# A change to a kernel

A Trainium2 kernel in Tile for eight cores. Each change is traced through the code before it is run; then its result is given, and at the end why.

## The inputs

From the reference program:

~~~python
kernel_name = 'mk_macaron_d1_jaxref_r8_1e8380'
~~~

The reference program's inputs, by name, type and shape, before any split over the cores:

~~~text
L0_attn_x: bfloat16 [32, 256, 128]
L0_attn_in_w1: bfloat16 [512, 128]
L0_attn_conv_w1: bfloat16 [256, 1, 4]
L0_attn_conv_b1: bfloat16 [256]
L0_attn_xp_w1: bfloat16 [40, 256]
L0_attn_dtp_w1: bfloat16 [256, 8]
L0_attn_dtp_b1: bfloat16 [256]
L0_attn_A_log1: bfloat16 [256, 16]
L0_attn_Dvec1: bfloat16 [256]
L0_attn_out_w1: bfloat16 [128, 256]
L0_attn_in_w2: bfloat16 [512, 128]
L0_attn_conv_w2: bfloat16 [256, 1, 4]
L0_attn_conv_b2: bfloat16 [256]
L0_attn_xp_w2: bfloat16 [40, 256]
L0_attn_dtp_w2: bfloat16 [256, 8]
L0_attn_dtp_b2: bfloat16 [256]
L0_attn_A_log2: bfloat16 [256, 16]
L0_attn_Dvec2: bfloat16 [256]
L0_attn_out_w2: bfloat16 [128, 256]
L0_ffn_gate_w: bfloat16 [8, 128]
L0_ffn_wg: bfloat16 [8, 512, 128]
L0_ffn_wu: bfloat16 [8, 512, 128]
L0_ffn_wd: bfloat16 [8, 128, 512]
~~~

## The kernel

This version passes the check below.

~~~python
import numpy as np
from concourse import mybir
import concourse.bass as bass
AF = mybir.ActivationFunctionType
ALU = mybir.AluOpType
AX = mybir.AxisListType
BF = mybir.dt.bfloat16
F32 = mybir.dt.float32
NB, L, H = 4, 256, 128
E, I = 8, 512
DI, NS, K = 256, 16, 4
P = 128
def input_shard_spec():
    return {"L0_attn_x": (("core_a", "core_b", "hbm"), None, None)}
def kernel(tc, ins, outs):
    nc = tc.nc
    V, S, G, T = nc.vector, nc.scalar, nc.gpsimd, nc.tensor
    x_in = ins["L0_attn_x"]
    out = outs[0]
    ident_d = nc.inline_tensor(np.eye(P, dtype=np.float32), name="ident_c")
    anti_d = nc.inline_tensor(np.ascontiguousarray(np.eye(P, dtype=np.float32)[::-1]), name="anti_c")
    from contextlib import ExitStack
    es = ExitStack()
    cp = es.enter_context(tc.sbuf_pool(name="const", bufs=1))
    wp = es.enter_context(tc.sbuf_pool(name="work", bufs=2))
    pp = es.enter_context(tc.psum_pool(name="ps", bufs=2))
    dp = es.enter_context(tc.tile_pool(name="dram", bufs=2, space=bass.MemoryType.DRAM))
    ph = {}
    def psum(shape, dt=F32):
        return pp.tile(shape, dt, name="mm", tag="mm")
    identf = cp.tile([P, P], F32, name="identf")
    antif = cp.tile([P, P], F32, name="antif")
    ident = cp.tile([P, P], BF, name="ident")
    anti = cp.tile([P, P], BF, name="anti")
    nc.sync.dma_start(out=identf[:], in_=ident_d[:, :])
    nc.scalar.dma_start(out=antif[:], in_=anti_d[:, :])
    V.tensor_copy(ident[:], identf[:])
    V.tensor_copy(anti[:], antif[:])
    ebase = cp.tile([P, 4, 8], F32, name="ebase")
    V.memset(ebase[:], float(np.e))
    ones1 = cp.tile([P, 1], F32, name="ones1")
    V.memset(ones1[:], 1.0)
    mhalf = cp.tile([P, 2], F32, name="mhalf")
    V.memset(mhalf[:], -0.5)
    x_sb = []
    for b in range(NB):
        xb = cp.tile([P, 2, H], BF, name=f"xb{b}")
        xf = cp.tile([P, 2, H], F32, name=f"xf{b}")
        nc.sync.dma_start(out=xb[:], in_=x_in[b].rearrange("(p k) h -> p k h", k=2))
        V.tensor_copy(xf[:], xb[:])
        x_sb.append(xf)
    gate_n = cp.tile([E, H], BF, name="gate_n")
    nc.sync.dma_start(out=gate_n[:], in_=ins["L0_ffn_gate_w"][:, :])
    gateT = cp.tile([H, E], BF, name="gateT")
    tp = psum([P, 1024], BF)
    T.transpose(tp[:, :E], gate_n[:], ident[:E, :E])
    V.tensor_copy(gateT[:], tp[:, :E])
    wgT = cp.tile([H, E, I], BF, name="wgT")
    wuT = cp.tile([H, E, I], BF, name="wuT")
    wdT = cp.tile([P, E, 4, H], BF, name="wdT")
    def load_expert(e):
        wgn = ph['w'].tile([P, 4, H], BF, name="wgn", bufs=3)
        wun = ph['w'].tile([P, 4, H], BF, name="wun", bufs=3)
        wdn = ph['w'].tile([H, I], BF, name="wdn", bufs=3)
        nc.sync.dma_start(out=wgn[:], in_=ins["L0_ffn_wg"][e].rearrange("(p c) h -> p c h", c=4))
        nc.scalar.dma_start(out=wun[:], in_=ins["L0_ffn_wu"][e].rearrange("(p c) h -> p c h", c=4))
        nc.sync.dma_start(out=wdn[:], in_=ins["L0_ffn_wd"][e])
        t1 = psum([P, 1024], BF)
        for c in range(4):
            T.transpose(t1[:, c * P:(c + 1) * P], wgn[:, c], ident[:])
        for c in range(4):
            T.transpose(t1[:, 512 + c * P:512 + (c + 1) * P], wun[:, c], ident[:])
        V.tensor_copy(wgT[:, e], t1[:, :512])
        S.copy(wuT[:, e], t1[:, 512:])
        t2 = psum([P, 1024], BF)
        wv = wdn[:].rearrange("h (p c) -> h c p", c=4)
        for c in range(4):
            T.transpose(t2[:, c * P:(c + 1) * P], wv[:, c], ident[:])
        V.tensor_copy(wdT[:, e], t2[:, :512].rearrange("p (c h) -> p c h", c=4))
    M = []
    def load_mamba(s):
        m = {}
        inw = ph['w'].tile([P, 4, H], BF, name="inw")
        nc.sync.dma_start(out=inw[:], in_=ins["L0_attn_in_w" + s].rearrange("(c p) h -> p c h", p=P))
        small = ph['w'].tile([P, 2, 31], BF, name="small")
        for (nm, lo, w) in (("conv_w", 0, 4), ("conv_b", 4, 1), ("dtp_w", 5, 8), ("dtp_b", 13, 1),
                            ("A_log", 14, 16), ("Dvec", 30, 1)):
            a = ins["L0_attn_" + nm + s]
            src = a.rearrange("(c p) -> p c", p=P).unsqueeze(2) if len(a.shape) == 1 else (
                a.rearrange("(c p) o k -> p c (o k)", p=P) if len(a.shape) == 3 else a.rearrange("(c p) k -> p c k", p=P))
            nc.scalar.dma_start(out=small[:, :, lo:lo + w], in_=src, allow_slow_non_contiguous=True)
        smf = cp.tile([P, 2, 31], F32, name="smf" + s)
        V.tensor_copy(smf[:], small[:])
        m["sm"] = smf
        A = cp.tile([P, 2, NS], F32, name="A" + s)
        S.activation(A[:], smf[:, :, 14:30], AF.Exp)
        V.tensor_scalar(A[:], A[:], -1.0, None, ALU.mult)
        m["A"] = A
        xpn = ph['w'].tile([40, DI], BF, name="xpn")
        nc.sync.dma_start(out=xpn[:], in_=ins["L0_attn_xp_w" + s][:, :])
        ouw = ph['w'].tile([P, DI], BF, name="ouw")
        nc.sync.dma_start(out=ouw[:], in_=ins["L0_attn_out_w" + s][:, :])
        cw = ph['w'].tile([P, 2, 4, H], BF, name="cw")
        for h in range(2):
            for k in range(4):
                V.tensor_scalar(cw[:, h, k], inw[:, h], smf[:, h, k:k + 1], None, ALU.mult)
        xiT = cp.tile([H, 2, 4, P], BF, name="xiT" + s)
        t1 = psum([P, 1024], BF)
        for h in range(2):
            for k in range(4):
                T.transpose(t1[:, (h * 4 + k) * P:(h * 4 + k + 1) * P], cw[:, h, k], ident[:])
        S.copy(xiT[:].rearrange("p a b c -> p (a b c)"), t1[:])
        zT = cp.tile([H, 2, P], BF, name="zT" + s)
        outT = cp.tile([P, 2, H], BF, name="outT" + s)
        xpT = cp.tile([P, 2, 40], BF, name="xpT" + s)
        dtT = ph['w'].tile([8, 2, P], BF, name="dtT")
        t2 = psum([P, 1024], BF)
        for h in range(2):
            T.transpose(t2[:, h * P:(h + 1) * P], inw[:, 2 + h], ident[:])
            T.transpose(t2[:, 256 + h * P:256 + (h + 1) * P], ouw[:, h * P:(h + 1) * P], ident[:])
            T.transpose(t2[:, 512 + h * 40:512 + (h + 1) * 40], xpn[:, h * P:(h + 1) * P], ident[:40, :40])
            T.transpose(t2[:8, 640 + h * P:640 + (h + 1) * P], small[:, h, 5:13], ident[:])
        V.tensor_copy(zT[:].rearrange("p a b -> p (a b)"), t2[:, :256])
        V.tensor_copy(outT[:].rearrange("p a b -> p (a b)"), t2[:, 256:512])
        V.tensor_copy(xpT[:].rearrange("p a b -> p (a b)"), t2[:, 512:592])
        V.tensor_copy(dtT[:].rearrange("p a b -> p (a b)"), t2[:8, 640:896])
        t3 = psum([P, 512])
        for h in range(2):
            T.matmul(t3[:, h * 256:(h + 1) * 256], xpn[:8, h * P:(h + 1) * P], dtT[:].rearrange("p a b -> p (a b)"),
                     start=True, stop=True)
        wdt = cp.tile([P, 2, DI], BF, name="wdt" + s)
        V.tensor_copy(wdt[:].rearrange("p a b -> p (a b)"), t3[:])
        dD = cp.tile([P, 2, P], BF, name="dD" + s)
        for h in range(2):
            V.tensor_scalar(dD[:, h], ident[:], smf[:, h, 30:31], None, ALU.mult)
        m.update(xiT=xiT, zT=zT, outT=outT, xpT=xpT, wdt=wdt, dD=dD)
        M.append(m)
    def layernorm(b):
        xf = x_sb[b]
        st = wp.tile([P, 2, 6], F32, name="st", bufs=4)
        mv = wp.tile([P, 2, 2], F32, name="mv", bufs=4)
        rs = wp.tile([P, 2], F32, name="rs", bufs=4)
        xn = wp.tile([P, 2, H], BF, name="xn", bufs=4)
        for k in range(2):
            V.bn_stats(st[:, k], xf[:, k])
            V.bn_aggr(mv[:, k], st[:, k])
        V.tensor_scalar(rs[:], mv[:, :, 1], 1e-5, None, ALU.add)
        G.tensor_tensor(rs[:], rs[:], mhalf[:], ALU.pow)
        for k in range(2):
            V.tensor_scalar(xn[:, k], xf[:, k], mv[:, k, 0:1], rs[:, k:k + 1], ALU.subtract, ALU.mult)
        return xn
    def route(p):
        xnT = wp.tile([H, 4, P], BF, name="xnT", bufs=2)
        tx = psum([P, 1024], BF)
        for i in range(2):
            xn = layernorm(2 * p + i)
            for k in range(2):
                T.transpose(tx[:, (2 * i + k) * P:(2 * i + k + 1) * P], xn[:, k], ident[:])
        S.copy(xnT[:].rearrange("p a b -> p (a b)"), tx[:, :512])
        lg_ps = psum([P, 512])
        for k in range(4):
            T.matmul(lg_ps[:, k * 8:(k + 1) * 8], xnT[:, k], gateT[:], start=True, stop=True)
        sh = [P, 4, 8]
        lg = wp.tile(sh, F32, name="lg")
        V.tensor_copy(lg[:].rearrange("p a b -> p (a b)"), lg_ps[:, :32])
        srt = wp.tile(sh, F32, name="srt")
        for k in range(4):
            V.max(srt[:, k], lg[:, k])
        d = wp.tile(sh, F32, name="d")
        V.tensor_tensor(d[:], lg[:], srt[:, :, 0:1].broadcast_to(sh), ALU.subtract)
        G.tensor_tensor(d[:], ebase[:], d[:], ALU.pow)
        msk = wp.tile(sh, F32, name="msk")
        V.tensor_tensor(msk[:], lg[:], srt[:, :, 1:2].broadcast_to(sh), ALU.is_ge)
        V.tensor_tensor(d[:], d[:], msk[:], ALU.mult)
        sm = wp.tile([P, 4], F32, name="sm")
        V.reduce_sum(sm[:], d[:], axis=AX.X)
        V.tensor_scalar(sm[:], sm[:], 2.0, None, ALU.mult)
        V.reciprocal(sm[:], sm[:])
        w = wp.tile(sh, BF, name="w")
        V.tensor_tensor(w[:], d[:], sm[:].unsqueeze(2).broadcast_to(sh), ALU.mult)
        wt_ps = psum([P, 1024], BF)
        for k in range(4):
            T.transpose(wt_ps[:8, k * P:(k + 1) * P], w[:, k], ident[:])
        wt = wp.tile([8, 512], BF, name="wt")
        V.tensor_copy(wt[:], wt_ps[:8, :512])
        wt_d = dp.tile([8, 512], BF, name="wt_d")
        nc.sync.dma_start(out=wt_d[:], in_=wt[:])
        wrep = ph['w'].tile([P, 8, 512], BF, name="wrep", bufs=1)
        nc.sync.dma_start(out=wrep[:], in_=wt_d[:].unsqueeze(0).broadcast_to([P, 8, 512]))
        xw = ph['w'].tile([H, 8, 512], BF, name="xw", bufs=2)
        xv = xnT[:].rearrange("p a b -> p (a b)")
        V.tensor_tensor(xw[:], wrep[:], xv.unsqueeze(1).broadcast_to([P, 8, 512]), ALU.mult)
        return xv, xw
    def moe(p, mp, rt):
        xv, xw = rt
        acc = mp.tile([P, 4, H], F32, name="acc", bufs=2)
        for e in range(E):
            for ic in range(4):
                g = mp.tile([P, 512], F32, name="g", bufs=2)
                u = mp.tile([P, 512], F32, name="u", bufs=2)
                T.matmul(g[:], wgT[:, e, ic * P:(ic + 1) * P], xv, start=True, stop=True)
                T.matmul(u[:], wuT[:, e, ic * P:(ic + 1) * P], xw[:, e], start=True, stop=True)
                sg = ph['w'].tile([P, 512], BF, name="sg", bufs=3)
                S.activation(sg[:], g[:], AF.Silu)
                hd = ph['w'].tile([P, 512], BF, name="hd", bufs=3)
                V.tensor_tensor(hd[:], sg[:], u[:], ALU.mult)
                for k in range(4):
                    T.matmul(acc[:, k], hd[:, k * P:(k + 1) * P], wdT[:, e, ic],
                             start=(e == 0 and ic == 0 and k == 0), stop=(e == E - 1 and ic == 3),
                             skip_group_check=True)
                yield
        for i in range(2):
            xb = x_sb[2 * p + i]
            V.tensor_tensor(xb[:], xb[:], acc[:, 2 * i:2 * i + 2], ALU.add)
        yield
    D = []
    for r in range(2):
        D.append(dict(
            xc=cp.tile([P, 2, 2, 512], BF, name=f"xc{r}"), sz=cp.tile([P, 2, 2, 512], BF, name=f"sz{r}"),
            dl=cp.tile([P, 2, 2, 512], F32, name=f"dl{r}"), ds=cp.tile([P, 2, 512], F32, name=f"ds{r}"),
            du=cp.tile([P, 2, 2, 512], BF, name=f"du{r}"), cbu=cp.tile([P, 2, 512], BF, name=f"cbu{r}"),
            bc=dp.tile([32, 2, 512], BF, name=f"bc{r}", bufs=1)))
    ones16 = cp.tile([16, P], BF, name="ones16")
    V.memset(ones16[:], 1.0)
    def pre(p):
        c0 = p * 256
        xns = [layernorm(2 * p + i) for i in range(2)]
        yield
        for r in range(2):
            m, d = M[r], D[r]
            sm = m["sm"]
            tx = psum([P, 2, 2, P])
            for i in range(2):
                for k in range(2):
                    T.matmul(tx[:, k, i], xns[i][:, k if r == 0 else 1 - k], ident[:] if r == 0 else anti[:],
                             start=True, stop=True)
            xT = wp.tile([H, 2, 2, 2 + P], BF, name="xT")
            G.memset(xT[:, :, :, 0:2], 0.0)
            S.copy(xT[:, :, :, 2:], tx[:])
            yield
            for h in range(2):
                xc_ps = psum([P, 2, 2, P])
                for q in range(2):
                    for tap in range(4):
                        o = q - 3 + tap
                        T.matmul(xc_ps[:, q], m["xiT"][:, h, tap], xT[:, o % 2, :, 2 + o // 2:2 + o // 2 + P],
                                 start=(tap == 0), stop=(tap == 3))
                S.activation(d["xc"][:, h, :, c0:c0 + 256], xc_ps[:].rearrange("p a b c -> p a (b c)"), AF.Silu,
                             bias=sm[:, h, 4:5])
                z_ps = psum([P, 2, 2, P])
                for q in range(2):
                    T.matmul(z_ps[:, q], m["zT"][:, h], xT[:, q, :, 2:], start=True, stop=True)
                S.activation(d["sz"][:, h, :, c0:c0 + 256], z_ps[:].rearrange("p a b c -> p a (b c)"), AF.Silu)
                yield
            xs = [d["xc"][:, kk, :, c0:c0 + 256] for kk in range(2)]
            bc_ps = psum([P, 2, 256])
            for kk in range(2):
                T.matmul(bc_ps[:32], m["xpT"][:, kk, 8:40], xs[kk], start=(kk == 0), stop=(kk == 1))
            bc = wp.tile([32, 2, 256], BF, name="bc")
            S.copy(bc[:], bc_ps[:32])
            nc.sync.dma_start(out=d["bc"][:, :, c0:c0 + 256], in_=bc[:])
            c_ps = psum([P, 512])
            for kk in range(2):
                T.matmul(c_ps[:16, :256], m["xpT"][:, kk, 24:40], d["xc"][:, kk, 0, c0:c0 + 256],
                         start=(kk == 0), stop=(kk == 1))
            cb = wp.tile([16, 256], BF, name="cb")
            V.tensor_tensor(cb[:], bc[:16, 0], c_ps[:16, :256], ALU.mult)
            yield
            cb_ps = psum([P, 512])
            T.matmul(cb_ps[:, :256], ones16[:], cb[:], start=True, stop=True)
            cbr = wp.tile([P, 256], BF, name="cbr", bufs=4)
            S.copy(cbr[:], cb_ps[:, :256])
            d[f"cbr{p}"] = cbr
            yield
    def gates(p, r):
        c0 = p * 256
        m, d = M[r], D[r]
        sm = m["sm"]
        for h in range(2):
            dl_ps = psum([P, 2, 256])
            for kk in range(2):
                T.matmul(dl_ps[:], m["wdt"][:, kk, h * P:(h + 1) * P], d["xc"][:, kk, :, c0:c0 + 256],
                         start=(kk == 0), stop=(kk == 1))
            lo = wp.tile([P, 2, 256], F32, name="lo")
            V.tensor_scalar(lo[:], dl_ps[:], sm[:, h, 13:14], 30.0, ALU.add, ALU.min)
            S.activation(lo[:], lo[:], AF.Exp)
            S.activation(lo[:], lo[:], AF.Ln, bias=ones1[:])
            dl = d["dl"][:, h, :, c0:c0 + 256]
            V.scalar_tensor_tensor(dl, dl_ps[:], sm[:, h, 13:14], lo[:], ALU.add, ALU.max)
            V.tensor_tensor(d["du"][:, h, :, c0:c0 + 256], dl, d["xc"][:, h, :, c0:c0 + 256], ALU.mult)
            G.tensor_tensor(d["ds"][:, h, c0:c0 + 256], d["dl"][:, h, 0, c0:c0 + 256], d["dl"][:, h, 1, c0:c0 + 256],
                            ALU.add)
            G.tensor_tensor(d["cbu"][:, h, c0:c0 + 256], d["du"][:, h, 0, c0:c0 + 256], d[f"cbr{p}"][:], ALU.mult)
    def core(r, sp):
        m, d = M[r], D[r]
        A = m["A"]
        ygs = []
        for h in range(2):
            y_ps = sp.tile([P, 2, 512], F32, name="y", bufs=1)
            T.matmul(y_ps[:, 0], m["dD"][:, h], d["xc"][:, h, 0], start=True, stop=False)
            T.matmul(y_ps[:, 1], m["dD"][:, h], d["xc"][:, h, 1], start=True, stop=False)
            for q in range(8):
                n0 = 2 * q
                br = ph['w'].tile([P, 2, 2, 512], BF, name="br", bufs=3)
                cr = ph['w'].tile([P, 2, 2, 512], BF, name="cr", bufs=3)
                nc.sync.dma_start(out=br[:], in_=d["bc"][n0:n0 + 2].unsqueeze(0).broadcast_to([P, 2, 2, 512]))
                nc.sync.dma_start(out=cr[:, :, 1], in_=d["bc"][16 + n0:18 + n0, 1].unsqueeze(0).broadcast_to([P, 2, 512]))
                nc.sync.dma_start(out=cr[:, :, 0, 0:511],
                                  in_=d["bc"][16 + n0:18 + n0, 0, 1:512].unsqueeze(0).broadcast_to([P, 2, 511]))
                pd = ph['w'].tile([P, 2, 512], F32, name="pd", bufs=3)
                ao = ph['w'].tile([P, 2, 512], BF, name="ao", bufs=3)
                ae = ph['w'].tile([P, 2, 512], BF, name="ae", bufs=3)
                for n in range(2):
                    sc = A[:, h, n0 + n:n0 + n + 1]
                    S.activation(ao[:, n], d["dl"][:, h, 1], AF.Exp, scale=sc)
                    S.activation(pd[:, n], d["ds"][:, h], AF.Exp, scale=sc)
                    S.activation(ae[:, n, 0:511], d["dl"][:, h, 0, 1:512], AF.Exp, scale=sc)
                G.memset(pd[:].rearrange("p n (b j) -> p n b j", b=NB)[:, :, :, 0:1], 0.0)
                G.memset(ae[:].rearrange("p n (b j) -> p n b j", b=NB)[:, :, :, 127:128], 0.0)
                z = ph['w'].tile([P, 2, 2, 512], BF, name="z", bufs=2)
                V.tensor_tensor(z[:], br[:], d["du"][:, h].unsqueeze(1).broadcast_to([P, 2, 2, 512]), ALU.mult)
                v = ph['w'].tile([P, 2, 512], BF, name="v", bufs=2)
                V.tensor_tensor(v[:], ao[:], z[:, :, 0], ALU.mult)
                db = sp.tile([P, 2, 512], F32, name="db", bufs=2)
                for n in range(2):
                    T.matmul(db[:, n], ident[:], z[:, n, 1], start=True, stop=False)
                    T.matmul(db[:, n], ident[:], v[:, n], start=False, stop=True)
                hs = ph['w'].tile([P, 2, 512], BF, name="hs", bufs=3)
                V.tensor_tensor_scan(hs[:].rearrange("p a b -> p (a b)"), pd[:].rearrange("p a b -> p (a b)"),
                                     db[:].rearrange("p a b -> p (a b)"), 0.0, ALU.mult, ALU.add)
                to = ph['w'].tile([P, 2, 512], BF, name="to", bufs=3)
                t1 = ph['w'].tile([P, 2, 512], BF, name="t1", bufs=2)
                te = ph['w'].tile([P, 2, 512], BF, name="te", bufs=3)
                G.tensor_tensor(to[:], hs[:], cr[:, :, 1], ALU.mult)
                V.tensor_tensor(t1[:], hs[:], ae[:], ALU.mult)
                G.tensor_tensor(te[:, :, 0:511], t1[:, :, 0:511], cr[:, :, 0, 0:511], ALU.mult)
                for n in range(2):
                    last = q == 7 and n == 1
                    T.matmul(y_ps[:, 1], ident[:], to[:, n], start=False, stop=last)
                    T.matmul(y_ps[:, 0, 1:512], ident[:], te[:, n, 0:511], start=False, stop=False, skip_group_check=True)
            T.matmul(y_ps[:, 0], ident[:], d["cbu"][:, h], start=False, stop=True)
            yg = ph['w'].tile([P, 2, 512], BF, name="yg", bufs=3)
            V.tensor_tensor(yg[:], y_ps[:], d["sz"][:, h], ALU.mult)
            ygs.append(yg)
        for p in range(2):
            o_ps = psum([P, 4, H])
            for i in range(2):
                for k in range(2):
                    for h in range(2):
                        c = (2 * p + i) * P
                        T.matmul(o_ps[:, 2 * i + k], ygs[h][:, k, c:c + P], m["outT"][:, h], start=(h == 0), stop=(h == 1))
            for i in range(2):
                xb = x_sb[2 * p + i]
                V.tensor_tensor(xb[:], xb[:], o_ps[:, 2 * i:2 * i + 2], ALU.add)
    def finish(b):
        mine = cp.tile([P, 2 * H], BF, name=f"mine{b}")
        V.tensor_copy(mine[:], x_sb[b][:].rearrange("p a b -> p (a b)"))
        every = ph['w'].tile([P, 8, 2 * H], BF, name="every", bufs=1)
        with tc.collective(replica_groups=[list(range(8))], shared_outs=[every[:]], sems=1) as cc:
            (recv,) = cc.sems
            cc.remote_dma_broadcast_einops(every[:], mine[:], remote_sem=recv, repeat="R p f -> S p R f")
            cc.wait_inc(recv, 16, acquire=[every[:]])
        ov = out.rearrange("(r b) (p k) h -> b p r (k h)", b=NB, k=2)
        nc.sync.dma_start(out=ov[b], in_=every[:])
    def drain(*gens):
        live = list(gens)
        while live:
            for g in list(live):
                try:
                    next(g)
                except StopIteration:
                    live.remove(g)
    with tc.psum_pool(name="moe1", bufs=2) as mp, tc.sbuf_pool(name="moe1s", bufs=2) as ph["w"]:
        rt = [route(0)]
        m0 = moe(0, mp, rt[0])
        for e in range(E):
            load_expert(e)
            for _ in range(4):
                next(m0)
        rt.append(route(1))
        drain(m0)
        load_mamba("1")
        load_mamba("2")
        drain(moe(1, mp, rt[1]), pre(0))
    drain(pre(1))
    with tc.psum_pool(name="ssm", bufs=1, reuse_waits="tile") as sp, tc.sbuf_pool(name="ssms", bufs=2, reuse_waits="tile") as ph["w"]:
        for r in range(2):
            for p in range(2):
                gates(p, r)
        for r in range(2):
            core(r, sp)
    with tc.psum_pool(name="moe2", bufs=2, reuse_waits="tile") as mp, tc.sbuf_pool(name="moe2s", bufs=2, reuse_waits="tile") as ph["w"]:
        for p in range(2):
            drain(moe(p, mp, route(p)))
            for i in range(2):
                finish(2 * p + i)
    es.close()
~~~

## The check

Each version is built for the chip and then run in the instruction-level simulator with its race detector on. The run must end, and the outputs must be finite and agree with the reference within bounds. A version can fail by a data race, a semaphore race, a deadlock, NaN or inf, wrong values, a read of memory that it has not written, or a refusal by the build. The simulator fills memory that was never written with NaN and refuses most reads of bytes that still belong to an earlier tile. Tile gives a tile its slot at its first write; tiles of one tag take their slots in the order in which the code first writes them, while other ready work may be reordered; a deadlock over slots is found when the kernel is built.

## Change 1, to the kernel above

~~~diff
--- before.py
+++ after.py
@@ -36,12 +36,12 @@
     nc.scalar.dma_start(out=antif[:], in_=anti_d[:, :])
     V.tensor_copy(ident[:], identf[:])
     V.tensor_copy(anti[:], antif[:])
-    ebase = cp.tile([P, 4, 8], F32, name="ebase")
-    V.memset(ebase[:], float(np.e))
     ones1 = cp.tile([P, 1], F32, name="ones1")
     V.memset(ones1[:], 1.0)
-    mhalf = cp.tile([P, 2], F32, name="mhalf")
+    mhalf = cp.tile([P, 4], F32, name="mhalf")
     V.memset(mhalf[:], -0.5)
+    sel_d = nc.inline_tensor(np.repeat(np.eye(8, dtype=np.float32)[:, :, None], P, axis=2), name="sel_c")
+    sel = cp.tile([8, 8, P], BF, name="sel")
     x_sb = []
     for b in range(NB):
         xb = cp.tile([P, 2, H], BF, name=f"xb{b}")
@@ -135,27 +135,27 @@
             V.tensor_scalar(dD[:, h], ident[:], smf[:, h, 30:31], None, ALU.mult)
         m.update(xiT=xiT, zT=zT, outT=outT, xpT=xpT, wdt=wdt, dD=dD)
         M.append(m)
-    def layernorm(b):
-        xf = x_sb[b]
-        st = wp.tile([P, 2, 6], F32, name="st", bufs=4)
-        mv = wp.tile([P, 2, 2], F32, name="mv", bufs=4)
-        rs = wp.tile([P, 2], F32, name="rs", bufs=4)
-        xn = wp.tile([P, 2, H], BF, name="xn", bufs=4)
-        for k in range(2):
-            V.bn_stats(st[:, k], xf[:, k])
+    def layernorm(p):
+        st = wp.tile([P, 4, 6], F32, name="st")
+        mv = wp.tile([P, 4, 2], F32, name="mv")
+        rs = wp.tile([P, 4], F32, name="rs")
+        xn = wp.tile([P, 4, H], BF, name="xn", bufs=3)
+        for k in range(4):
+            V.bn_stats(st[:, k], x_sb[2 * p + k // 2][:, k % 2])
+        for k in range(4):
             V.bn_aggr(mv[:, k], st[:, k])
         V.tensor_scalar(rs[:], mv[:, :, 1], 1e-5, None, ALU.add)
         G.tensor_tensor(rs[:], rs[:], mhalf[:], ALU.pow)
-        for k in range(2):
-            V.tensor_scalar(xn[:, k], xf[:, k], mv[:, k, 0:1], rs[:, k:k + 1], ALU.subtract, ALU.mult)
+        for k in range(4):
+            V.tensor_scalar(xn[:, k], x_sb[2 * p + k // 2][:, k % 2], mv[:, k, 0:1], rs[:, k:k + 1],
+                            ALU.subtract, ALU.mult)
         return xn
-    def route(p):
-        xnT = wp.tile([H, 4, P], BF, name="xnT", bufs=2)
+    def route(p, fast):
+        xnT = wp.tile([H, 4, P], BF, name="xnT")
         tx = psum([P, 1024], BF)
-        for i in range(2):
-            xn = layernorm(2 * p + i)
-            for k in range(2):
-                T.transpose(tx[:, (2 * i + k) * P:(2 * i + k + 1) * P], xn[:, k], ident[:])
+        xn = layernorm(p)
+        for k in range(4):
+            T.transpose(tx[:, k * P:(k + 1) * P], xn[:, k], ident[:])
         S.copy(xnT[:].rearrange("p a b -> p (a b)"), tx[:, :512])
         lg_ps = psum([P, 512])
         for k in range(4):
@@ -166,30 +166,39 @@
         srt = wp.tile(sh, F32, name="srt")
         for k in range(4):
             V.max(srt[:, k], lg[:, k])
-        d = wp.tile(sh, F32, name="d")
-        V.tensor_tensor(d[:], lg[:], srt[:, :, 0:1].broadcast_to(sh), ALU.subtract)
-        G.tensor_tensor(d[:], ebase[:], d[:], ALU.pow)
-        msk = wp.tile(sh, F32, name="msk")
-        V.tensor_tensor(msk[:], lg[:], srt[:, :, 1:2].broadcast_to(sh), ALU.is_ge)
-        V.tensor_tensor(d[:], d[:], msk[:], ALU.mult)
-        sm = wp.tile([P, 4], F32, name="sm")
-        V.reduce_sum(sm[:], d[:], axis=AX.X)
-        V.tensor_scalar(sm[:], sm[:], 2.0, None, ALU.mult)
-        V.reciprocal(sm[:], sm[:])
+        df = wp.tile([P, 4], F32, name="df")
+        V.tensor_tensor(df[:], srt[:, :, 0], srt[:, :, 1], ALU.subtract)
+        S.activation(df[:], df[:], AF.Tanh, scale=0.5)
+        m1 = wp.tile(sh, F32, name="m1")
+        V.tensor_tensor(m1[:], lg[:], srt[:, :, 0:1].broadcast_to(sh), ALU.is_ge)
+        m2 = wp.tile(sh, F32, name="m2")
+        V.tensor_tensor(m2[:], lg[:], srt[:, :, 1:2].broadcast_to(sh), ALU.is_ge)
+        w2 = wp.tile([P, 4], F32, name="w2")
+        V.tensor_scalar(w2[:], df[:], -0.25, 0.25, ALU.mult, ALU.add)
+        V.tensor_scalar(df[:], df[:], 0.5, None, ALU.mult)
+        V.tensor_tensor(m1[:], m1[:], df[:].unsqueeze(2).broadcast_to(sh), ALU.mult)
+        V.tensor_tensor(m2[:], m2[:], w2[:].unsqueeze(2).broadcast_to(sh), ALU.mult)
         w = wp.tile(sh, BF, name="w")
-        V.tensor_tensor(w[:], d[:], sm[:].unsqueeze(2).broadcast_to(sh), ALU.mult)
+        V.tensor_tensor(w[:], m1[:], m2[:], ALU.add)
         wt_ps = psum([P, 1024], BF)
         for k in range(4):
             T.transpose(wt_ps[:8, k * P:(k + 1) * P], w[:, k], ident[:])
         wt = wp.tile([8, 512], BF, name="wt")
         V.tensor_copy(wt[:], wt_ps[:8, :512])
-        wt_d = dp.tile([8, 512], BF, name="wt_d")
-        nc.sync.dma_start(out=wt_d[:], in_=wt[:])
-        wrep = ph['w'].tile([P, 8, 512], BF, name="wrep", bufs=1)
-        nc.sync.dma_start(out=wrep[:], in_=wt_d[:].unsqueeze(0).broadcast_to([P, 8, 512]))
         xw = ph['w'].tile([H, 8, 512], BF, name="xw", bufs=2)
         xv = xnT[:].rearrange("p a b -> p (a b)")
-        V.tensor_tensor(xw[:], wrep[:], xv.unsqueeze(1).broadcast_to([P, 8, 512]), ALU.mult)
+        if fast < E:
+            wt_d = dp.tile([8, 512], BF, name="wt_d")
+            nc.sync.dma_start(out=wt_d[:], in_=wt[:])
+            wrep = ph['w'].tile([P, 8, 512], BF, name="wrep", bufs=1)
+            nc.sync.dma_start(out=wrep[:, fast:], in_=wt_d[fast:].unsqueeze(0).broadcast_to([P, 8 - fast, 512]))
+        for e in range(E):
+            if e < fast:
+                wr_ps = psum([P, 512])
+                T.matmul(wr_ps[:], sel[:, e], wt[:], start=True, stop=True)
+                V.tensor_tensor(xw[:, e], wr_ps[:], xv, ALU.mult)
+            else:
+                G.tensor_tensor(xw[:, e], wrep[:, e], xv, ALU.mult)
         return xv, xw
     def moe(p, mp, rt):
         xv, xw = rt
@@ -222,17 +231,19 @@
             bc=dp.tile([32, 2, 512], BF, name=f"bc{r}", bufs=1)))
     ones16 = cp.tile([16, P], BF, name="ones16")
     V.memset(ones16[:], 1.0)
-    def pre(p):
+    xns = {}
+    def pre(p, r):
         c0 = p * 256
-        xns = [layernorm(2 * p + i) for i in range(2)]
-        yield
-        for r in range(2):
+        if r == 0:
+            xns[p] = layernorm(p)
+            yield
+        if True:
             m, d = M[r], D[r]
             sm = m["sm"]
             tx = psum([P, 2, 2, P])
             for i in range(2):
                 for k in range(2):
-                    T.matmul(tx[:, k, i], xns[i][:, k if r == 0 else 1 - k], ident[:] if r == 0 else anti[:],
+                    T.matmul(tx[:, k, i], xns[p][:, 2 * i + (k if r == 0 else 1 - k)], ident[:] if r == 0 else anti[:],
                              start=True, stop=True)
             xT = wp.tile([H, 2, 2, 2 + P], BF, name="xT")
             G.memset(xT[:, :, :, 0:2], 0.0)
@@ -291,6 +302,7 @@
             G.tensor_tensor(d["ds"][:, h, c0:c0 + 256], d["dl"][:, h, 0, c0:c0 + 256], d["dl"][:, h, 1, c0:c0 + 256],
                             ALU.add)
             G.tensor_tensor(d["cbu"][:, h, c0:c0 + 256], d["du"][:, h, 0, c0:c0 + 256], d[f"cbr{p}"][:], ALU.mult)
+            yield
     def core(r, sp):
         m, d = M[r], D[r]
         A = m["A"]
@@ -301,7 +313,7 @@
             T.matmul(y_ps[:, 1], m["dD"][:, h], d["xc"][:, h, 1], start=True, stop=False)
             for q in range(8):
                 n0 = 2 * q
-                br = ph['w'].tile([P, 2, 2, 512], BF, name="br", bufs=3)
+                br = ph['w'].tile([P, 2, 2, 512], BF, name="br", bufs=2)
                 cr = ph['w'].tile([P, 2, 2, 512], BF, name="cr", bufs=3)
                 nc.sync.dma_start(out=br[:], in_=d["bc"][n0:n0 + 2].unsqueeze(0).broadcast_to([P, 2, 2, 512]))
                 nc.sync.dma_start(out=cr[:, :, 1], in_=d["bc"][16 + n0:18 + n0, 1].unsqueeze(0).broadcast_to([P, 2, 512]))
@@ -317,9 +329,9 @@
                     S.activation(ae[:, n, 0:511], d["dl"][:, h, 0, 1:512], AF.Exp, scale=sc)
                 G.memset(pd[:].rearrange("p n (b j) -> p n b j", b=NB)[:, :, :, 0:1], 0.0)
                 G.memset(ae[:].rearrange("p n (b j) -> p n b j", b=NB)[:, :, :, 127:128], 0.0)
-                z = ph['w'].tile([P, 2, 2, 512], BF, name="z", bufs=2)
+                z = ph['w'].tile([P, 2, 2, 512], BF, name="z", bufs=3)
                 V.tensor_tensor(z[:], br[:], d["du"][:, h].unsqueeze(1).broadcast_to([P, 2, 2, 512]), ALU.mult)
-                v = ph['w'].tile([P, 2, 512], BF, name="v", bufs=2)
+                v = ph['w'].tile([P, 2, 512], BF, name="v", bufs=3)
                 V.tensor_tensor(v[:], ao[:], z[:, :, 0], ALU.mult)
                 db = sp.tile([P, 2, 512], F32, name="db", bufs=2)
                 for n in range(2):
@@ -329,7 +341,7 @@
                 V.tensor_tensor_scan(hs[:].rearrange("p a b -> p (a b)"), pd[:].rearrange("p a b -> p (a b)"),
                                      db[:].rearrange("p a b -> p (a b)"), 0.0, ALU.mult, ALU.add)
                 to = ph['w'].tile([P, 2, 512], BF, name="to", bufs=3)
-                t1 = ph['w'].tile([P, 2, 512], BF, name="t1", bufs=2)
+                t1 = ph['w'].tile([P, 2, 512], BF, name="t1", bufs=3)
                 te = ph['w'].tile([P, 2, 512], BF, name="te", bufs=3)
                 G.tensor_tensor(to[:], hs[:], cr[:, :, 1], ALU.mult)
                 V.tensor_tensor(t1[:], hs[:], ae[:], ALU.mult)
@@ -338,8 +350,9 @@
                     last = q == 7 and n == 1
                     T.matmul(y_ps[:, 1], ident[:], to[:, n], start=False, stop=last)
                     T.matmul(y_ps[:, 0, 1:512], ident[:], te[:, n, 0:511], start=False, stop=False, skip_group_check=True)
+                yield
             T.matmul(y_ps[:, 0], ident[:], d["cbu"][:, h], start=False, stop=True)
-            yg = ph['w'].tile([P, 2, 512], BF, name="yg", bufs=3)
+            yg = ph['w'].tile([P, 2, 512], BF, name="yg", bufs=2)
             V.tensor_tensor(yg[:], y_ps[:], d["sz"][:, h], ALU.mult)
             ygs.append(yg)
         for p in range(2):
@@ -370,28 +383,34 @@
                     next(g)
                 except StopIteration:
                     live.remove(g)
+    from itertools import chain
     with tc.psum_pool(name="moe1", bufs=2) as mp, tc.sbuf_pool(name="moe1s", bufs=2) as ph["w"]:
-        rt = [route(0)]
+        load_expert(0)
+        rt = [route(0, 3)]
+        sel_f = ph["w"].tile([8, 8, P], F32, name="sel_f", bufs=1)
+        nc.scalar.dma_start(out=sel_f[:], in_=sel_d[:, :, :])
+        G.tensor_copy(sel[:], sel_f[:])
         m0 = moe(0, mp, rt[0])
-        for e in range(E):
+        for e in range(1, E):
             load_expert(e)
             for _ in range(4):
                 next(m0)
-        rt.append(route(1))
+        rt.append(route(1, 0))
         drain(m0)
         load_mamba("1")
         load_mamba("2")
-        drain(moe(1, mp, rt[1]), pre(0))
-    drain(pre(1))
+        drain(moe(1, mp, rt[1]), pre(0, 0))
+    drain(pre(1, 0))
     with tc.psum_pool(name="ssm", bufs=1, reuse_waits="tile") as sp, tc.sbuf_pool(name="ssms", bufs=2, reuse_waits="tile") as ph["w"]:
-        for r in range(2):
-            for p in range(2):
-                gates(p, r)
-        for r in range(2):
-            core(r, sp)
+        drain(gates(0, 0), gates(1, 0))
+        c0 = core(0, sp)
+        next(c0)
+        next(c0)
+        drain(chain(pre(0, 1), pre(1, 1), gates(0, 1), gates(1, 1)), c0)
+        drain(core(1, sp))
     with tc.psum_pool(name="moe2", bufs=2, reuse_waits="tile") as mp, tc.sbuf_pool(name="moe2s", bufs=2, reuse_waits="tile") as ph["w"]:
         for p in range(2):
-            drain(moe(p, mp, route(p)))
+            drain(moe(p, mp, route(p, 3 - 3 * p)))
             for i in range(2):
                 finish(2 * p + i)
     es.close()
~~~

### Trace

1. Hunks in order.
- Constants: `ebase` goes, `mhalf` widens to `[P, 4]`, an inline DRAM tensor `sel_d` [8,8,128] appears, and `sel` [8, 8, P] BF is declared in the const pool.
- `layernorm(p)` handles a pair of batches; `xn` becomes [P,4,H], bufs=3.
- `route(p, fast)`: weights come from a Tanh; experts below `fast` replicate weights by a matmul with `sel`, the rest by the DRAM `wt_d`/`wrep` path and a G multiply.
- `pre(p, r)` is split by direction, with `xns` as a dict; `gates` and `core` become generators.
- Buffer counts: `br` 3 to 2, `z`, `v`, `t1` 2 to 3, `yg` 3 to 2.
- Driver: `load_expert(0)` and `route(0, 3)` come first, then `sel_f` and the copy to `sel`; `pre(.,1)` and `gates(.,1)` interleave with `core(0)`; moe2 calls `route(p, 3 - 3 * p)`.

2. `mhalf` and `layernorm`. `G.tensor_tensor(rs[:], rs[:], mhalf[:], ALU.pow)` has [P,4] on all three operands, all in SBUF. `mhalf` is filled by `V.memset` before any call. `xn[:, k]` takes x_sb index `2 * p + k // 2` and half `k % 2`: for p=1, k=3 that is batch 3, half 1. The transposes place block k at column k*128, the old `2*i+k` order. Values agree.

3. Are the new routing weights the same numbers? With gap d between the two largest logits, t = tanh(d/2). The old weight of the top expert was 0.5/(1+e^-d) = 0.25+0.25t, and the second had 0.25-0.25t. Now `w2` = 0.25-0.25t is formed before `df` is overwritten with 0.5t. `m1` marks the maximum and `m2` both: top = 0.5t+0.25-0.25t = 0.25+0.25t; second = 0.25-0.25t. Equal; `ebase` has no remaining reader.

4. The replication matmul: `T.matmul(wr_ps[:], sel[:, e], wt[:], start=True, stop=True)`. Stationary is [8,128], moving [8,512], output [128,512] F32, 2 KiB, one bank. With `sel[k,e,:]` = 1 only at k=e, each output partition receives row e of `wt`. The product reads one PSUM operand on VectorE, which may take one. GpSimd gets only `xw`, `wrep` and `xv`, all SBUF, so no PSUM reaches it. Shapes and engines are sound provided `sel` holds its constants.

5. Who writes `sel` before its first read? The declaration `sel = cp.tile([8, 8, P], BF, name="sel")` writes nothing. The only writer is `G.tensor_copy(sel[:], sel_f[:])` in the driver. The order there is `load_expert(0)`, `rt = [route(0, 3)]`, then the `sel_f` tile and its DMA, then that copy.

6. Could the body of `route` be deferred past that copy? `route` has no `yield`; it ends in `return xv, xw`, so the call traces all its instructions at once. The generators are `moe`, `pre`, `gates` and `core`. With fast=3, e=0, 1, 2 pass `if e < fast` and trace three matmuls reading `sel[:, 0..2]` before any write to `sel` is traced.

7. Could dependency tracking put the copy first? Dependencies follow the accesses in code order. A read with a later write is write-after-read: the copy must follow the matmuls. It cannot become their producer. Nothing else fills `sel`: the old code has no such tile, and `sel_d` reaches only `sel_f`. So the first `sel` matmul has no written stationary operand, and its tile has not received a slot by a first write. The simulator's NaN fill and read check cover this. The later `route(0, 3)` in moe2 would read a filled `sel`, but comes far later.

8. Remaining places: `xn` slots. Three slots; the order is route(0), route(1), pre(0,0), pre(1,0). The fourth takes route(0)'s slot, whose transposes are traced long before. `xns[0]` and `xns[1]` stay live until `pre(0,1)` and `pre(1,1)`; the next `xn`, in moe2, takes route(1)'s slot, and the sixth takes pre(0)'s after its readers are traced. `cbr` has four tiles and four slots. Both hold.

9. Interleaving. `core(0)` reads D[0] and M[0]; both `gates(.,0)` drain first. Chained work writes D[1]: 5+5+2+2 = 14 yields against 16-2 = 14 left in `core(0)`. `core(1)` starts only after the drain. `xns` were normalised before `core(0)` alters `x_sb`, as originally. The ssm PSUM is 2 (y) + 4 (db) + 2 (mm) = 8 banks, and moe1 is 2+2+2+2 = 8.

10. SBUF in the ssm phase, per partition. Const: identities 1536, `ones1`/`mhalf`/`sel` 2068, x 6144, gates 272, experts 24576, mamba 10288, D 53248, `ones16` 256, `mine` 2048; total 100436. Work: 19968, with `xn` 3072, `lo` 4096 and the rest. Phase: br 8192, cr and pd and z 12288 each, eight tags (ao, ae, v, hs, to, t1, te at 6144, yg at 4096) 47104; total 92160. Sum 212564 against about 212,800: about 250 bytes spare. Rounding small tiles to 32 bytes adds under 200, though the Trainium skill gives the limit only as approximate. Coarser allocator padding is not settled by the printed lines.

11. Weighing. The read of `sel` in `route(0, 3)` precedes its only writer in traced order and holds on every schedule; no ordering line can reverse it. The space margin is narrow but sums below the limit. The expected failure is a read of never-written memory at the first `sel` matmul; a build refusal over the unplaced tile or the tight space is the lesser possibility.

Verdict before the run: it reads memory that it has not written, or goes out of bounds (chance of passing: 3 in 100).

### Result

The version read memory that it had not written, or went out of bounds.

~~~text
concourse.bass_interp.WorkerFailure: Worker process crashed during simulation: 1 (exit code 1), 2 (exit code 1), 3 (exit code 1), 4 (exit code 1), 5 (exit code 1), 6 (exit code 1), 7 (exit code 1), 8 (exit code 1)
Worker 1 raised RuntimeError: Attempt to read data for sbuf tensor sel_117 (id: 12) accessed memory that's uninitialized
(The other workers' errors are in this exception's `raised`, and on stderr.)
~~~

## Trying a fix

Steps 5 to 7 found it: the message's `sel_117` is the const tile `sel`, read by the matmuls of `route(0, 3)` before `G.tensor_copy(sel[:], sel_f[:])`. The three lines that load and copy the constants must precede that call; no other tile shows this slip.

~~~diff
--- before.py
+++ after.py
@@ -387,8 +387,8 @@
     with tc.psum_pool(name="moe1", bufs=2) as mp, tc.sbuf_pool(name="moe1s", bufs=2) as ph["w"]:
         load_expert(0)
-        rt = [route(0, 3)]
         sel_f = ph["w"].tile([8, 8, P], F32, name="sel_f", bufs=1)
         nc.scalar.dma_start(out=sel_f[:], in_=sel_d[:, :, :])
         G.tensor_copy(sel[:], sel_f[:])
+        rt = [route(0, 3)]
         m0 = moe(0, mp, rt[0])
         for e in range(1, E):
~~~

The matmuls of `route(0, 3)` now depend on a copy traced before them, so all of `sel` is written when they read it. No tile or count changes, and the failing version had already been built and reached simulation, so space should hold. What remains is a fault hidden behind the first read, perhaps in the interleaved `core(0)` phase or the second `moe`; the trace's counts speak against one. Chance of passing: 90 in 100.

The patched version passed the check.

The run confirms that all of `sel` is written before its first read and that no second fault was hidden behind it; the patched version was not run on a chip. The patch cures the fault and keeps the whole change. It gives up only that route(0, 3) could be traced before the load and copy. The three lines could also stand above `load_expert(0)`.

## Why change 1 failed

The rule that decides comes from how Tile tracks dependencies: by the accesses in the order in which the code issues them, so a write issued after a read can only wait for it. Before the change nothing depended on driver order here: `route` filled `wrep` by its own DMA just ahead of the multiply that read it.

A chip would meet the fault too (not run): the code gives those matmuls no defined stationary operand, so `xw` for experts 0 to 2 of the first pair of batches would be built from leftover bytes.

The trace in hindsight. Steps 5 to 7 decided it. Step 10 has a false count: "Rounding small tiles to 32 bytes adds under 200". Rounded per tile it is 28 for `ones1`, 16 for `mhalf`, 16 for `gateT`, 16 for the two `smf`, and 32 each for `rs`, `df`, `w2` and `xT`: 204, leaving only a small part of the spare bytes. Its other sums recount correctly. The result settles the doubts of steps 10 and 11 over space and an unplaced tile: the build went through and the simulation ran, and the patched version keeps the same tiles.

To carry over. When a change adds a constant tile that is filled in driver code, check that its filling copy is issued before the first instruction that reads it, since Tile orders a later write after that read. A plain function issues its reads when it is called, a generator as it is advanced.
